# A change to a kernel

A Trainium2 kernel in raw Bass. Each change is traced through the code before it is run; then its result is given, and at the end why.

## The inputs

From the reference program:

~~~python
kernel_name = 'mk_early_fusion_d1_tok_img256_r4_139581'
~~~

The reference program's inputs, by name, type and shape:

~~~text
x: float32 [64, 64, 75, 3]
txt: float32 [64, 32, 64]
L0_tok_A: float32 [75, 75]
L0_tok_W0: float32 [3, 128]
L0_tok_b0: float32 [128]
L0_tok_g0: float32 [128]
L0_tok_be0: float32 [128]
L0_tok_m0: float32 [128]
L0_tok_v0: float32 [128]
L0_tok_W1: float32 [128, 128]
L0_tok_b1: float32 [128]
L0_tok_g1: float32 [128]
L0_tok_be1: float32 [128]
L0_tok_m1: float32 [128]
L0_tok_v1: float32 [128]
L0_tok_W2: float32 [128, 64]
L0_tok_b2: float32 [64]
L0_tok_g2: float32 [64]
L0_tok_be2: float32 [64]
L0_tok_m2: float32 [64]
L0_tok_v2: float32 [64]
L0_attn_Wq: float32 [64, 64]
L0_attn_bq: float32 [64]
L0_attn_Wk: float32 [64, 64]
L0_attn_bk: float32 [64]
L0_attn_Wv: float32 [64, 64]
L0_attn_bv: float32 [64]
L0_ffn_ln_w: float32 [64]
L0_ffn_ln_b: float32 [64]
L0_ffn_W: float32 [64, 64]
L0_ffn_b: float32 [64]
~~~

## The kernel

This version passes the check below. Parts that the changes do not touch are left out, as marked.

~~~python
from contextlib import ExitStack
import numpy as np
import concourse.bass as bass
from concourse import mybir
F32 = mybir.dt.float32
F16 = mybir.dt.float16
BF16 = mybir.dt.bfloat16
I32 = mybir.dt.int32
ALU = mybir.AluOpType
ACT = mybir.ActivationFunctionType
AX_X = mybir.AxisListType.X
RMAX = bass.bass_isa.ReduceOp.max
P = 128
B, T, V, CIN = 64, 64, 75, 3
FRAMES = B * T
C = 128
D = 64
TXT = 32
S = T + TXT
EPS = 1e-5
QUART = 4
GF = 5
GV = GF * V
PAIRS = QUART // 2
# ... lines 25 to 27 left out
HC = CHUNKS // 2 * C
GROUPS = 205
QF = GROUPS * GF
# ... lines 31 to 35 left out
FCH = 6
FR = B * S // P // FCH
# ... lines 38 to 42 left out
BANDW = sum(w for f, w in SPAN)
# ... lines 44 to 53 left out
def build(nc, x_v, txt, AT, A, W0T, W1, W2, par01, par1, par2, weights, out):
    zs = nc.dram_tensor("z_rows", [GROUPS, 2, 2, CIN, PAIRS * HC], F16, kind="Internal").ap()
    h2_dram = nc.dram_tensor("h2_rows", [B * S, D], F32, kind="Internal").ap()
    ctx = ExitStack()
    def sb(name, shape, dt=F32):
        return ctx.enter_context(nc.sbuf_tensor(name, shape, dt))
    def sem(name):
        return ctx.enter_context(nc.semaphore(name))
    with ctx:
        ps = ctx.enter_context(nc.psum_tensor("ps", [P, 8, 512], F32))
        AThi = sb("AThi", [P, BANDW], F16)
        ATlo = sb("ATlo", [P, BANDW], F16)
        abar = sb("abar", [P, GF, V])
        W0K = sb("W0K", [P, C], F16)
        W1hi = sb("W1hi", [P, C], F16)
        W1lo = sb("W1lo", [P, C], F16)
        W1s = sb("W1s", [P, C])
        negb1 = sb("negb1", [P, 1])
        W2s = sb("W2s", [P, D])
        b2row = sb("b2row", [P, D])
# ... lines 74 to 86 stand in the diff
    for half in range(2):
        eng.dma_start(zst[HALF * half:HALF * half + 4 * CIN, par],
# ... lines 89 to 95 stand in the diff
        def sem(name):
            return ctx.enter_context(nc.semaphore(name))
        XW = QUART * GF * CIN * ZF
        ZP = CIN * ZF
# ... lines 100 to 121 left out
        bpart = sb("bpart", [P, 3], F16)
        ones = sb("ones", [P, P])
# ... lines 124 to 136 left out
        chain = sem("vector_chain")
        id_made = sem("ident_made")
        var_ready = sem("var_ready")
        root_ready = sem("root_ready")
# ... lines 141 to 168 left out
        with nc.Block() as block:
# ... lines 170 to 179 left out
            def _(sp):
                for k in range(ZK):
                    if k == 2:
                        sp.wait_ge(loaded, NPAR * 16)
                    sp.dma_start(xs[:, k, :], x_v[:, k]).then_inc(x_loaded[k], 16)
                band_half(sp, 0)
                sp.wait_ge(zst_clear, 1)
                for k in range(ZK):
                    store_z(sp, z_stored[k][0], k, (0, 1), False)
                    if k < 2:
                        for stored in z_stored[0]:
                            sp.wait_ge(stored, ZSTORES * 16)
                        fetch(sp, zs, zst, zst_loaded, k, k)
            @block.scalar
            def _(act):
# ... lines 195 to 199 left out
                act.dma_start(row1[:].rearrange("p i c -> p (i c)"),
                              par1.rearrange("i c -> (i c)").partition_broadcast(P)).then_inc(loaded, 16)
                act.dma_start(row2[:].rearrange("p i c -> p (i c)"),
                              par2.rearrange("i c -> (i c)").partition_broadcast(P)).then_inc(loaded, 16)
                act.dma_start(w2[:], W2).then_inc(loaded, 16)
                def z_whole(n):
                    act.wait_ge(z_ready, n + 1)
                    k, q = divmod(n, QUART)
                    nc.scalar.activation(zf[0:ZP, k, :, q // 2, :, q % 2, :],
                                         ps[0:ZP, n % BANKS, 0:GP].rearrange("p (h t e) -> p h t e", h=2, e=HALF),
                                         ACT.Identity).then_inc(zf_done, 1)
                def roots():
                    act.wait_ge(var_ready, 3)
                    nc.scalar.activation(rc[:, 1, :], rc[:, 0, :], ACT.Sqrt).then_inc(root_ready, 1)
                    nc.scalar.activation(r1[:, 1, :], r1[:, 0, :], ACT.Sqrt).then_inc(root_ready, 1)
                    nc.scalar.activation(r2[:, 1, :], r2[:, 0, :], ACT.Sqrt).then_inc(root_ready, 1)
                def z_high(k):
                    act.wait_ge(zf_done, (k + 1) * QUART)
                    nc.scalar.activation(high(k), whole(k), ACT.Identity,
                                         scale=sz[0:ZP, :]).then_inc(zhi_done, 1)
# ... lines 220 to 227 left out
                for half in range(2):
                    act.wait_ge(band_loaded[half], len(pieces) * 16)
                nc.scalar.activation(AThi[:], band[:], ACT.Identity, scale=sc[:, 4:5]).then_inc(hi_made, 1)
                z_high(1)
                nc.scalar.activation(W1hi[:], w1[:], ACT.Identity, scale=sc[:, 7:8]).then_inc(hi_made, 1)
# ... lines 233 to 237 left out
            @block.gpsimd
            def _(pool):
                pool.memset(band[:], 0.0).then_inc(band_clear, 1)
                pool.memset(ident[:], 0.0).then_inc(id_made, 1)
                pool.wait_ge(id_made, 1)
                pool.affine_select(out=ident[:], in_=ident[:], compare_op=ALU.not_equal, fill=1.0, base=0,
                                   pattern=[[-1, P]], channel_multiplier=1).then_inc(id_made, 1)
                band_half(pool, 1)
# ... lines 246 to 251 stand in the diff
                    store_z(pool, z_stored[k][1], k, (2,), True)
            @block.vector
            def _(dve):
                done = [0]
                def link(ins):
                    done[0] += 1
                    ins.then_inc(chain, 1)
                    dve.wait_ge(chain, done[0])
                def together(steps):
                    for ins in steps:
                        ins.then_inc(chain, 1)
                    done[0] += len(steps)
                    dve.wait_ge(chain, done[0])
# ... lines 265 to 276 left out
                v_.tensor_scalar(rc[:, 0, :], cols[:, :, 4], EPS, None, ALU.add).then_inc(var_ready, 1)
                v_.tensor_scalar(r1[:, 0, :], row1[:, 4, :], EPS, None, ALU.add).then_inc(var_ready, 1)
                v_.tensor_scalar(r2[:, 0, :], row2[:, 4, :], EPS, None, ALU.add).then_inc(var_ready, 1)
                x_max(1)
                dve.wait_ge(root_ready, 3)
# ... lines 282 to 347 left out
                for i, src in enumerate((part[:, 0, :], part[:, 0, :], part[:, 1, :], part[:, 1, :], bpart[:])):
                    v_.tensor_copy(stack[:].rearrange("p (h r) -> p h r", h=2)[:, :, 3 * i:3 * i + 3],
                                   src.rearrange("p (one r) -> p one r", one=1).to_broadcast([P, 2, 3])).then_inc(stack_ready, 1)
# ... lines 351 to 364 left out
            def _(pe):
# ... lines 366 to 379 left out
                for n in range(ZN):
                    mix_input(n)
                    if n == 3:
                        pe.wait_ge(pool_filled, 1)
                        pe.wait_ge(abar_ready, 1)
                        nc.tensor.matmul(ps[:, BANKS, 0:1], ones[0:V, :], acol[:, 1:2], start=True, stop=True)
                        pe.wait_ge(loaded, NPAR * 16)
                        nc.tensor.matmul(ps[:, BANKS, 2 * C:2 * C + V], ones[0:V, :], a_rows[:], start=True, stop=True).then_inc(asum_ready, 1)
                    if n == 11:
                        pe.wait_ge(cvec_ready, 1)
                        nc.tensor.matmul(ps[:, BANKS, D:2 * D], cvec[:], w2[:], start=True, stop=True).then_inc(const_ready, 1)
                    if n == 15:
# ... lines 392 to 398 stand in the diff
        def sem(name):
            return ctx.enter_context(nc.semaphore(name))
        y0hi = sb("y0hi", [P, 2, PAIRS, 2 * HC], F16)
# ... lines 402 to 424 left out
        def steps(eng, body):
            for it in range(3):
                body(it, it % 2, (it - 1) // 2)
            with eng.Fori(1, LAST // 2 - 1) as k:
                body(k * 2 + 1, 1, k)
                body(k * 2 + 2, 0, k)
            body(LAST - 1, 1, LAST // 2 - 1)
            body(LAST, 0, LAST // 2 - 1, last=True)
# ... lines 433 to 438 left out
        with nc.Block() as block:
            @block.sync
            def _(sp):
                for pair in z_stored[1:]:
                    for stored_k in pair:
                        sp.wait_ge(stored_k, ZSTORES * 16)
                def body(it, par, pair, last=False):
                    if not isinstance(it, int) or it + 2 <= LAST:
# ... lines 447 to 452 stand in the diff
                    n = y0_unit(it, p)
                    if late(n, 1):
                        pe.wait_ge(y0f_done, n)
                        pe.wait_ge(y0lo_by_dve, n)
                    pe.wait_ge(zst_loaded[par], loads * (2 * 16))
                    for t in range(CHUNKS // 2):
                        for half in range(2):
                            rows = slice(HALF * half, HALF * half + HALF)
                            c0 = p * HC + t * C
                            last = nc.tensor.matmul(ps[:, Y0B + half, t * C:(t + 1) * C], zst[rows, par, c0:c0 + C],
                                                    W0K[rows, :], start=True, stop=True, skip_group_check=True)
# ... lines 464 to 481 left out
                def layer1(it, par, p):
# ... lines 483 to 489 left out
                    nc.tensor.matmul(o, W1lo[:], z1hi[:, par, p, :], start=False, stop=True).then_inc(y1_ready[0], 1)
# ... lines 491 to 493 left out
                    nc.tensor.matmul(ps[:, Y1B + 1, 0:GV], W1s[:], z1f[:, par, p, :], start=True, stop=True).then_inc(y1_ready[1], 1)
                layer0(0, 0, 1, 1)
                layer0(0, 0, 0, 1)
                def body(it, par, pair, last=False):
                    if not last:
                        layer0(it + 1, 1 - par, 1, pair + 2)
                    mix(it, par, 0)
                    mix(it, par, 1)
                    if not last:
                        layer0(it + 1, 1 - par, 0, pair + 2)
                    if late(it, 1):
                        layer1(it - 1, 1 - par, 1)
                    layer1(it, par, 0)
# ... lines 507 to 509 left out
            def _(act):
# ... lines 511 to 523 left out
                def body(it, par, pair, last=False):
                    if not last:
                        y0_high(it + 1, 1 - par, 1)
                    z1_high(it, par, 0)
                    if not last:
                        y0_high(it + 1, 1 - par, 0)
                    z1_high(it, par, 1)
                steps(act, body)
            @block.gpsimd
            def _(pool):
# ... lines 534 to 537 left out
                def halve(it, par, p):
# ... lines 539 to 542 left out
                    nc.gpsimd.tensor_tensor(y[:, :, U1:2 * U1], y[:, :, U1:2 * U1], y[:, :, 0:U1], ALU.add).then_inc(halved, 1)
                    pool.wait_ge(halved, n + 1)
                    nc.gpsimd.tensor_tensor(y[:, :, U2:V], y[:, :, U2:V], y[:, :, U1:U2], ALU.add).then_inc(quartered, 1)
                y0_low(0, 0, 1)
                y0_low(0, 0, 0)
                def body(it, par, pair, last=False):
                    if not last:
                        y0_low(it + 1, 1 - par, 1)
                    if late(it, 1):
                        halve(it - 1, 1 - par, 0)
                    if not last:
                        y0_low(it + 1, 1 - par, 0)
                    if late(it, 1):
                        halve(it - 1, 1 - par, 1)
# ... lines 557 to 560 left out
            def _(dve):
                def y0_low(it, par, p):
                    dve.wait_ge(y0hi_done, y0_unit(it, p) * 2 + 2)
                    nc.vector.scalar_tensor_tensor(y0lo[:, par, p, HC:2 * HC], ps[:, Y0B + 1, 0:HC], 0.0,
                                                   y0hi[:, par, p, HC:2 * HC], ALU.max, ALU.subtract).then_inc(y0lo_by_dve, 1)
                def z1_low(it, par, p):
                    dve.wait_ge(z1hi_done, pair_unit(it, p) + 1)
                    nc.vector.tensor_tensor(z1lo[:, par, p, :], ps[:, Z1B + 2 * p, 0:GV],
                                            z1hi[:, par, p, :], ALU.subtract).then_inc(z1lo_done, 1)
# ... lines 570 to 574 left out
                def pool_nodes(it, par):
                    dve.wait_ge(quartered, it * PAIRS + PAIRS)
                    nc.vector.tensor_reduce(pooledT[:, :, bass.ds(it * GF, GF)], y1[:, par, :, :, U2:V], AX_X,
                                            ALU.add).then_inc(pooled, 1)
                y0_low(0, 0, 1)
                y0_low(0, 0, 0)
                def body(it, par, pair, last=False):
                    if late(it, 1):
                        weigh(it - 1, 1 - par, 0, 1)
                    if late(it, 2):
                        pool_nodes(it - 2, par)
                    if not last:
                        y0_low(it + 1, 1 - par, 1)
                    z1_low(it, par, 0)
                    if late(it, 1):
                        weigh(it - 1, 1 - par, 1, 0)
                        weigh(it - 1, 1 - par, 1, 1)
                    if not last:
                        y0_low(it + 1, 1 - par, 0)
                    z1_low(it, par, 1)
                    weigh(it, par, 0, 0)
                steps(dve, body)
                weigh(LAST, 0, 0, 1)
                pool_nodes(LAST - 1, 1)
# ... lines 599 to 625 stand in the diff
                attend["sync"](sp)
# ... lines 627 to 773 stand in the diff
    v_ = nc.vector
    NG = 16
    GB = B // NG
    GP = GB // 2
    SCALE = float(D) ** -0.5
    def sb(name, shape, dt=F32):
        return ctx.enter_context(nc.sbuf_tensor(name, shape, dt))
    def sem(name):
        return ctx.enter_context(nc.semaphore(name))
# ... lines 783 to 787 left out
    val = sb("val", [S, B, D])
# ... lines 789 to 794 left out
    h2 = sb("h2", [S, B, D])
# ... lines 796 to 811 left out
    av_ready = sem("av_ready")
    av_done = sem("av_done")
    h2_done = sem("h2_done")
# ... lines 815 to 827 stand in the diff
        return bass.ds(g * n, n)
    def sync(sp):
        ready = 0
        for c in range(FCH):
            need = -(-(c + 1) * P * FR // (GB * S))
            with sp.Fori(ready, need) as g:
                sp.wait_ge(h2_done, g + 1)
                sp.dma_start(h2_dram.rearrange("(b s) d -> s b d", s=S)[:, grp(g)], h2[:, grp(g)]).then_inc(stored, 16)
            sp.wait_ge(stored, need * 16)
            if c >= 1:
# ... lines 838 to 844 stand in the diff
                if not isinstance(g, int) or g >= 1:
                    pool.wait_ge(hn_ready, g)
                nc.gpsimd.tensor_tensor(hc[:], h[:, grp(g), :], spread(mean[:, grp(g)], S, GB),
                                        ALU.subtract).then_inc(centred, 1)
                pool.wait_ge(centred, g + 1)
                if not isinstance(g, int) or g >= 1:
                    pool.wait_ge(hT_ready, g)
                nc.gpsimd.tensor_tensor(hn[:], hc[:], spread(rstd[:, grp(g)], S, GB), ALU.mult).then_inc(hn_ready, 1)
            if on(4):
                g = t - 4
# ... lines 855 to 862 stand in the diff
                pe.wait_ge(prT_done, g + 1)
                if not isinstance(g, int) or g >= 1:
                    pe.wait_ge(av_done, g)
                for i, j in enumerate(ORDER):
                    last = nc.tensor.matmul(ps[0:S, AV, j * D:(j + 1) * D], prT[:, i, :], val[:, bass.ds(g * GB + j, 1), :].rearrange("p one d -> p (one d)"),
                                            start=True, stop=True)
                last.then_inc(av_ready, 1)
            if on(2):
# ... lines 871 to 874 left out
                for j in ORDER:
                    half = slice(D * (j % 2), D * (j % 2) + D)
                    last = nc.tensor.matmul(ps[0:S, SC + j % 2, j // 2 * S:(j // 2 + 1) * S], qT[half, j // 2, :],
                                            kT[half, j // 2, :], start=True, stop=True)
# ... lines 879 to 900 left out
            if on(0):
                g = t
                pe.wait_ge(hn_ready, g + 1)
                if not isinstance(g, int) or g >= 1:
                    pe.wait_ge(hT_done, g)
                for i in range(GP):
# ... lines 907 to 913 stand in the diff
                g = t - 3
                act.wait_ge(prT_ready, g + 1)
                nc.scalar.activation(prT[:].rearrange("p b s -> p (b s)"), ps[0:S, PT, 0:GB * S],
                                     ACT.Identity).then_inc(prT_done, 1)
            if on(1):
                g = t - 1
                act.wait_ge(qk_ready, g + 1)
                for i, o in enumerate((qT, kT)):
                    nc.scalar.activation(o[:].rearrange("p g s -> p (g s)"), ps[:, QK, i * GP * S:(i + 1) * GP * S],
                                         ACT.Identity, bias=bqk[:, i:i + 1]).then_inc(qk_done, 1)
            if on(0):
                g = t
                act.wait_ge(hT_ready, g + 1)
                nc.scalar.activation(hT[:].rearrange("p g s -> p (g s)"), ps[:, HT, 0:GP * S],
                                     ACT.Identity).then_inc(hT_done, 1)
            if on(2):
                g = t - 2
                act.wait_ge(dif_done, g + 1)
                if not isinstance(g, int) or g >= 1:
                    act.wait_ge(den_done, g)
# ... lines 934 to 940 stand in the diff
                dve.wait_ge(av_ready, g + 1)
                dve.wait_ge(inv_done, g + 1)
                v_.tensor_tensor(h2[:, grp(g), :], ps[0:S, AV, 0:GB * D].rearrange("p (b d) -> p b d", d=D),
# ... lines 944 to 949 left out
            if on(3):
                g = t - 3
                dve.wait_ge(exp_done, g + 1)
                v_.tensor_reduce(den[:, grp(g)].rearrange("p (j i) -> p i j", i=2), pr[:].rearrange("p (i j) s -> p i j s", i=2),
                                 AX_X, ALU.add).then_inc(den_done, 1)
            if on(2):
# ... lines 956 to 959 left out
                v_.tensor_tensor(dif[:].rearrange("p (i j) s -> p i j s", i=2), scores,
                                 top[:].rearrange("p (i j one) -> p i j one", i=2, one=1).to_broadcast([S, 2, GP, S]),
                                 ALU.subtract).then_inc(dif_done, 1)
            if on(1):
                g = t - 1
                dve.wait_ge(val_ready, g + 1)
                v_.tensor_tensor(val[:, grp(g), :], ps[0:S, VB, 0:GB * D].rearrange("p (b d) -> p b d", d=D),
                                 bvrow[0:S].rearrange("p (one d) -> p one d", one=1).to_broadcast([S, GB, D]),
                                 ALU.add).then_inc(val_done, 1)
            if on(3):
# ... lines 970 to 978 stand in the diff
    TB = CH
    NG = 6
    N = ITERS * CH
    LAG = 5
    def sb(name, shape, dt=F32):
        return ctx.enter_context(nc.sbuf_tensor(name, shape, dt))
    def sem(name):
        return ctx.enter_context(nc.semaphore(name))
    x0 = sb("x0", [P, CH, W])
    th = sb("th", [P, 2, W])
    g_ = sb("g", [P, NG, CR, D])
    gn = sb("gn", [P, 2, CP, P])
    gT = sb("gT", [P, 2, CP * P])
# ... lines 992 to 1004 stand in the diff
    y0_made = sem("y0_made")
    y_ready = [sem("y_ready_by_tensor"), sem("y_ready_by_vector")]
    g_done = sem("g_done")
# ... lines 1008 to 1015 left out
    def steps(eng, body, before=None):
        for s in range(2 * CH):
            if before and s < CH:
                before(s)
            body(s, s % CH, lambda lag, s=s: s - lag >= 0, lambda lag, s=s: (s - lag) // 2 - CH // 2)
        with eng.Fori(1, ITERS - 1) as it:
            for c in range(CH):
                body(it * CH + CH + c, c, lambda lag: True, lambda lag, c=c: it * (CH // 2) + (c - lag) // 2)
        for s in range(N, N + LAG):
            body(s, s - N, lambda lag, s=s: 0 <= s - lag < N, lambda lag, s=s: (s - lag) // 2 - CH // 2)
# ... lines 1026 to 1031 left out
    def means(pairs, b):
        return pairs[:, b].rearrange("p j (i k) -> p (j i) k", i=2)[:, :, 1]
    def rows(c):
        return h2[:, c, :].rearrange("p (r d) -> p r d", d=D)
# ... lines 1036 to 1039 left out
    def sync(sp):
        for c in range(CH):
            sp.wait_ge(out_done, c + 1)
            sp.dma_start(out_rows[c], h2[:, c, :]).then_inc(stored, 16)
        sp.wait_ge(stored, CH * 16)
    def pool_root(pool, c):
        pool.wait_ge(var0_done, c + 1)
        nc.gpsimd.tensor_tensor(rs0[:, c, :], var0[:, c, :], expo[:], ALU.pow).then_inc(rs0_done, 1)
    def pool_centre(pool, c):
        pool.wait_ge(var0_done, c + 1)
# ... lines 1050 to 1058 stand in the diff
            pool_centre(pool, CENTRE_AT.index(t))
    def gpsimd(pool):
        def before(s):
            if s in LATE_STATS_AT:
                pool_root(pool, EARLY + LATE_STATS_AT.index(s))
        def body(s, c, on, half):
            if on(1):
                n, b = s - 1, (c - 1) % 2
                pool.wait_ge(var_done, n + 1)
                if late(n, 2):
                    pool.wait_ge(gn_done, n - 1)
                nc.gpsimd.tensor_tensor(rs[:, b, :], var[:, b, :], expo[:], ALU.pow).then_inc(rs_done, 1)
        steps(pool, body, before)
    def scalar(act):
        nc.scalar.activation(warm[:], ident[:, 0:1], ACT.Silu)
        def body(s, c, on, half):
            if on(0):
# ... lines 1076 to 1079 left out
                if late(s, CH + 2):
                    act.wait_ge(y_ready[c % 2], half(2) + 1)
# ... lines 1082 to 1085 left out
            if on(1):
# ... lines 1087 to 1089 left out
                else:
                    act.wait_ge(y_ready[cn % 2], half(1) + 1)
                if late(n, NG):
                    act.wait_ge(gn_done, n - NG + 1)
                nc.scalar.activation(g_[:, cn % NG].rearrange("p r d -> p (r d)"), x0[:, cn, :] if opening(n) else ps[:, cn, :],
                                     ACT.Silu).then_inc(g_done, 1)
            if on(4):
# ... lines 1097 to 1100 left out
                nc.scalar.activation(gT[:, b, :], ps[:, TB + b, :], ACT.Identity).then_inc(gT_done, 1)
        steps(act, body)
    def tensor(pe):
        def body(s, c, on, half):
            if on(5):
                n, cn, b = s - 5, (c - 5) % CH, (c - 5) % 2
                pe.wait_ge(gT_done, n + 1)
                nc.tensor.matmul(ps[:, cn, :], ones[:], brow[:], start=True, stop=False, skip_group_check=True)
                for j in range(CP):
                    last = nc.tensor.matmul(ps[:, cn, j * P:(j + 1) * P], gT[:, b, j * P:(j + 1) * P], wf,
                                            start=False, stop=(j == CP - 1), skip_group_check=True)
                last.then_inc(x_ready, 1)
            if on(0) and c % 2 == 0 and not opening(s):
                pe.wait_ge(th_done, s + 1)
                nc.tensor.matmul(ps[:, c, :], pct[:], th[:, c % 2, :], start=False, stop=True,
                                 skip_group_check=True).then_inc(y_ready[0], 1)
            if on(3):
                n, b = s - 3, (c - 3) % 2
                pe.wait_ge(gn_done, n + 1)
                if late(n, 2):
                    pe.wait_ge(gT_done, n - 1)
                for j in range(CP):
                    last = nc.tensor.transpose(ps[:, TB + b, j * P:(j + 1) * P], gn[:, b, j, :], ident[:])
                last.then_inc(gT_ready, 1)
        steps(pe, body)
# ... lines 1126 to 1145 left out
    def vector(dve):
        def before(s):
            if s in LATE_STATS_AT:
                c = EARLY + LATE_STATS_AT.index(s)
                first_statistics(dve, c)
                v_.tensor_tensor(x0[:, c, :].rearrange("p (r d) -> p r d", d=D), rows(c),
                                 spread(means(bs0, c), P, CR), ALU.subtract).then_inc(centred[1], 1)
            if s in LATE_SCALE_AT:
                c = EARLY + LATE_SCALE_AT.index(s)
                dve.wait_ge(centred[1], c - EARLY + 1)
                first_scale(dve, c)
        def body(s, c, on, half):
# ... lines 1158 to 1182 left out
    prepare = {"gpsimd": prepare_pool, "vector": prepare_vector}
    return prepare, {"sync": sync, "gpsimd": gpsimd, "tensor": tensor, "scalar": scalar, "vector": vector}
TOK = ["b", "g", "be", "m", "v"]
def kernel(**inputs):
# ... lines 1187 to 1189 left out
    frames = a["x"].reshape(FRAMES, V, CIN)[np.minimum(np.arange(QUART * QF), FRAMES - 1)]
# ... lines 1191 to 1217 left out
~~~

## The check

Each version is built for the chip and then run in the instruction-level simulator with its race detector on. The run must end, and the outputs must be finite and agree with the reference within bounds. A version can fail by a data race, a semaphore race, a deadlock, NaN or inf, wrong values, a read of memory that it has not written, or a refusal by the build. The simulator fills memory that was never written with NaN and refuses most reads of bytes that still belong to an earlier tile.

## Change 1, to the kernel above

~~~diff
--- before.py
+++ after.py
@@ -74,13 +74,31 @@
         ident = sb("ident", [P, P])
         zst = sb("z_static", [P, 2, PAIRS * HC], F16)
         pooledT = sb("pooledT", [P, QUART, QF])
+        w4 = sb("w4", [P, 4, P])
+        wcol = sb("wcol", [P, 4])
+        wrow = sb("wrow", [P, 2, D])
+        wfT = sb("wfT", [D, D])
+        h = sb("h", [S, B, D])
+        w_clear = sem("w_clear")
+        w_loaded = sem("w_loaded")
+        txt_loaded = sem("txt_loaded")
+        def load_last(eng):
+            W4, w_cols, w_rows = weights
+            eng.dma_start(h[T:S], txt.rearrange("b s d -> s b d")).then_inc(txt_loaded, 16)
+            eng.wait_ge(w_clear, 1)
+            for i in range(2):
+                half = slice(D * i, D * i + D)
+                eng.dma_start(w4[half, :, half], W4).then_inc(w_loaded, 16)
+                eng.dma_start(wcol[half, :], w_cols).then_inc(w_loaded, 16)
+            eng.dma_start(wfT[:], W4[:, 3, :]).then_inc(w_loaded, 16)
+            eng.dma_start(wrow[:].rearrange("p i d -> p (i d)"), w_rows.partition_broadcast(P)).then_inc(w_loaded, 16)
         z_stored = [(sem(f"z_stored_by_sync{k}"), sem(f"z_stored_by_pool{k}")) for k in range(ZK)]
         zst_loaded = [sem(f"z_static_loaded{i}") for i in range(2)]
         with nc.sbuf_tensor("zp", [P, ZK, 2, 2, PAIRS * HC], F16) as zp:
             setup(nc, ps, x_v, AT, A, W0T, W1, W2, par01, par1, par2, zs, zp, zst, z_stored, zst_loaded,
-                  AThi, ATlo, abar, W0K, W1hi, W1lo, W1s, negb1, W2s, b2row, ident)
-            tokenise(nc, ps, zs, zst, z_stored, zst_loaded, pooledT, AThi, ATlo, abar, W0K, W1hi, W1lo, W1s, negb1)
-        fuse(nc, ps, pooledT, h2_dram, txt, weights, W2s, b2row, ident, out)
+                  AThi, ATlo, abar, W0K, W1hi, W1lo, W1s, negb1, W2s, b2row, ident, w4, w_clear)
+            tokenise(nc, ps, zs, zst, z_stored, zst_loaded, pooledT, AThi, ATlo, abar, W0K, W1hi, W1lo, W1s, negb1, load_last)
+        fuse(nc, ps, pooledT, h2_dram, W2s, b2row, ident, w4, wcol, wrow, wfT, h, w_loaded, txt_loaded, out)
 ZSTORES = 2
 def fetch(eng, zs, zst, zst_loaded, it, par):
     src = zs[bass.ds(it, 1)].rearrange("one h w c e -> h (one w c) e")
@@ -89,7 +107,7 @@
                       src[half].rearrange("(one r) e -> one r e", one=1).to_broadcast([2, 2 * CIN, PAIRS * HC])
                       ).then_inc(zst_loaded[par], 16)
 def setup(nc, ps, x_v, AT, A, W0T, W1, W2, par01, par1, par2, zs, zp, zst, z_stored, zst_loaded,
-          AThi, ATlo, abar, W0K, W1hi, W1lo, W1s, negb1, W2s, b2row, ident):
+          AThi, ATlo, abar, W0K, W1hi, W1lo, W1s, negb1, W2s, b2row, ident, w4, w_clear):
     with ExitStack() as ctx:
         def sb(name, shape, dt=F32):
             return ctx.enter_context(nc.sbuf_tensor(name, shape, dt))
@@ -246,6 +264,7 @@
                 pool.memset(ones[:], 1.0).then_inc(pool_filled, 1)
                 pool.memset(stack[:], 0.0).then_inc(pool_filled, 1)
                 pool.memset(zst[:], 1.0).then_inc(zst_clear, 1)
+                pool.memset(w4[:], 0.0).then_inc(w_clear, 1)
                 pool.wait_ge(max_ready, 1)
                 pool.partition_all_reduce(mxa[:], mx[:], P, RMAX).then_inc(max_all, 1)
                 for k in range(ZK):
@@ -392,7 +411,7 @@
                         pe.wait_ge(stack_ready, 5)
                         pe.wait_ge(id_made, 2)
                         nc.tensor.transpose(ps[:, BANKS, C:2 * C], stack[:], ident[:]).then_inc(stack_t, 1)
-def tokenise(nc, ps, zs, zst, z_stored, zst_loaded, pooledT, AThi, ATlo, abar, W0K, W1hi, W1lo, W1s, negb1):
+def tokenise(nc, ps, zs, zst, z_stored, zst_loaded, pooledT, AThi, ATlo, abar, W0K, W1hi, W1lo, W1s, negb1, load_last):
     with ExitStack() as ctx:
         def sb(name, shape, dt=F32):
             return ctx.enter_context(nc.sbuf_tensor(name, shape, dt))
@@ -447,6 +466,7 @@
                         sp.wait_ge(y0_ready, it * PAIRS + PAIRS)
                         fetch(sp, zs, zst, zst_loaded, it + 2, par)
                 steps(sp, body)
+                load_last(sp)
             @block.tensor
             def _(pe):
                 def layer0(it, par, p, loads):
@@ -599,27 +619,25 @@
                 weigh(LAST, 0, 1, 0)
                 weigh(LAST, 0, 1, 1)
                 pool_nodes(LAST, 0)
-def fuse(nc, ps, pooledT, h2_dram, txt, weights, W2s, b2row, ident, out):
+def fuse(nc, ps, pooledT, h2_dram, W2s, b2row, ident, w4, wcol, wrow, wfT, h, w_loaded, txt_loaded, out):
     with ExitStack() as keep:
         def kept(name, shape, dt=F32):
             return keep.enter_context(nc.sbuf_tensor(name, shape, dt))
-        w4 = kept("w4", [P, 4, P])
         wq, wk, wv, wf = (w4[:, i, :] for i in range(4))
-        wcol = kept("wcol", [P, 4])
-        wrow = kept("wrow", [P, 2, D])
         bqk, bvrow = wcol[:, 0:2], wrow[:, 0, :]
         pct = kept("pct", [P, P])
         ones = kept("ones_b", [P, P], BF16)
         brow = kept("brow", [P, FW], BF16)
+        expo = kept("expo", [P, FR])
         h2r = kept("h2r", [P, FCH, FW])
         h2_loaded = keep.enter_context(nc.semaphore("h2_loaded"))
-        h = kept("h", [S, B, D])
-        mean = kept("mean", [S, B])
+        pairs = kept("bn_pairs_h", [S, B // 2, 6])
+        mean = pairs[:].rearrange("p j (i k) -> p (j i) k", i=2)[:, :, 1]
         rstd = kept("rstd", [S, B])
-        tokens(nc, ps, pooledT, txt, weights, W2s, b2row, ident, w4, wcol, wrow,
-               pct, ones, brow, h, mean, rstd)
         with nc.Block() as block:
-            prepare, last_pass = feed_forward(nc, keep, ps, h2r, h2_loaded, ident, wf, pct, ones, brow, out)
+            prepare, last_pass = feed_forward(nc, keep, ps, h2r, h2_loaded, ident, wf, pct, ones, brow, expo, out)
+            token = tokens(nc, keep, ps, pooledT, W2s, b2row, ident, w4, wcol, wrow, wfT, w_loaded, txt_loaded,
+                           pct, ones, brow, expo, h, pairs, rstd)
             attend = attention(nc, keep, ps, h2_dram, h2r, h2_loaded, ident, wq, wk, wv, bqk, bvrow, h, mean, rstd)
             @block.sync
             def _(sp):
@@ -627,147 +645,147 @@
                 last_pass["sync"](sp)
             @block.gpsimd
             def _(pool):
-                attend["gpsimd"](pool, prepare["gpsimd"])
+                token["gpsimd"](pool)
+                attend["gpsimd"](pool, token["gpsimd_step"], prepare["gpsimd"])
                 last_pass["gpsimd"](pool)
             @block.tensor
             def _(pe):
-                attend["tensor"](pe)
+                token["tensor"](pe)
+                attend["tensor"](pe, token["tensor_step"])
                 last_pass["tensor"](pe)
             @block.scalar
             def _(act):
+                token["scalar"](act)
                 attend["scalar"](act)
                 last_pass["scalar"](act)
             @block.vector
             def _(dve):
-                attend["vector"](dve, prepare["vector"])
+                token["vector"](dve)
+                attend["vector"](dve, token["vector_step"], prepare["vector"])
                 last_pass["vector"](dve)
-def tokens(nc, ps, pooledT, txt, weights, W2s, b2row, ident, w4, wcol, wrow,
-           pct, ones, brow, h, mean, rstd):
-    W4, w_cols, w_rows = weights
+def tokens(nc, ctx, ps, pooledT, W2s, b2row, ident, w4, wcol, wrow, wfT, w_loaded, txt_loaded,
+           pct, ones, brow, expo, h, pairs, rstd):
     wf, ln_w, ln_b, bf = w4[:, 3, :], wcol[:, 2:3], wcol[:, 3:4], wrow[:, 1, :]
     v_ = nc.vector
-    NT = FRAMES // P
-    TG = 4
     BG = 8
+    NT = B // BG
+    AHEAD = 3
+    MEANS = (4, 3)
+    NW = 6
     frames = pooledT[:].rearrange("p q f -> p (q f)")
-    with ExitStack() as ctx:
-        def sb(name, shape, dt=F32):
-            return ctx.enter_context(nc.sbuf_tensor(name, shape, dt))
-        def sem(name):
-            return ctx.enter_context(nc.semaphore(name))
-        halves = sb("halves", [P, P])
-        wfT = sb("wfT", [D, D])
-        lbx = sb("lbx", [D, P])
-        bres = sb("bres", [P, 2, D])
-        bpart = sb("bias_part", [P, D], BF16)
-        bs = sb("bn_parts_h", [S, B, 6])
-        st = sb("st", [S, 6, B])
-        w_clear = sem("w_clear")
-        w_loaded = sem("w_loaded")
-        txt_loaded = sem("txt_loaded")
-        chain = sem("vector_chain2")
-        tok_ready = sem("tok_ready")
-        tok_done = sem("tok_done")
-        wl_ready = sem("wl_ready")
-        mean_ready = sem("mean_ready")
-        var_ready = sem("var_ready2")
-        root_ready = sem("root_ready2")
-        with nc.Block() as block:
-            @block.sync
-            def _(sp):
-                sp.dma_start(h[T:S], txt.rearrange("b s d -> s b d")).then_inc(txt_loaded, 16)
-            @block.scalar
-            def _(act):
-                act.wait_ge(w_clear, 1)
-                for i in range(2):
-                    half = slice(D * i, D * i + D)
-                    act.dma_start(w4[half, :, half], W4).then_inc(w_loaded, 16)
-                    act.dma_start(wcol[half, :], w_cols).then_inc(w_loaded, 16)
-                act.dma_start(wfT[:], W4[:, 3, :]).then_inc(w_loaded, 16)
-                act.dma_start(wrow[:].rearrange("p i d -> p (i d)"), w_rows.partition_broadcast(P)).then_inc(w_loaded, 16)
-                act.wait_ge(var_ready, 1)
-                nc.scalar.activation(st[:, 2, :], st[:, 1, :], ACT.Sqrt).then_inc(root_ready, 1)
-            @block.vector
-            def _(dve):
-                done = [0]
-                def link(ins):
-                    done[0] += 1
-                    ins.then_inc(chain, 1)
-                    dve.wait_ge(chain, done[0])
-                v_.memset(w4[:], 0.0).then_inc(w_clear, 1)
-                link(v_.memset(halves[:], 0.0))
-                for i in range(2):
-                    link(v_.memset(halves[D * i:D * i + D, D * i:D * i + D], 1.0 / D))
-                v_.memset(ones[:], 1.0)
-                v_.tensor_scalar(pct[:], ident[:], 0.01, None, ALU.mult)
-                link(v_.memset(brow[:], 0.0))
-                dve.wait_ge(txt_loaded, 16)
-                def fold_weights():
-                    dve.wait_ge(w_loaded, 6 * 16)
-                    link(v_.tensor_scalar(wf, wf, ln_w, D ** 0.5, ALU.mult, ALU.mult))
-                    v_.tensor_copy(lbx[:], ln_b[0:D].to_broadcast([D, P])).then_inc(wl_ready, 1)
-                    dve.wait_ge(mean_ready, 1)
-                    link(v_.tensor_tensor(wf, wf, ps[:, 4, 0:P], ALU.subtract))
-                    dve.wait_ge(mean_ready, 2)
-                    link(v_.tensor_tensor(bres[:, 0, :], bf, ps[:, 5, 0:D], ALU.add))
-                    for i in range(3):
-                        r = slice(32 * i, 32 * i + 1)
-                        v_.tensor_copy(brow[r, :].rearrange("p (r d) -> p r d", d=D),
-                                       bres[r, i % 2, :].rearrange("p (one d) -> p one d", one=1).to_broadcast([1, FR, D]))
-                        if i < 2:
-                            link(v_.tensor_copy(bpart[:], bres[:, i % 2, :]))
-                            link(v_.tensor_tensor(bres[:, 1 - i % 2, :], bres[:, i % 2, :], bpart[:], ALU.subtract))
-                def finish(g):
-                    dve.wait_ge(tok_ready, g + 1)
-                    v_.tensor_tensor(h[0:T, g * BG:(g + 1) * BG, :],
-                                     ps[0:T, 2 + g % 2, :].rearrange("p (b d) -> p b d", b=BG),
-                                     b2row[0:T].rearrange("p (one d) -> p one d", one=1).to_broadcast([T, BG, D]),
-                                     ALU.add).then_inc(tok_done, 1)
-                    dve.wait_ge(tok_done, g + 1)
-                    for b in range(g * BG, (g + 1) * BG):
-                        last = v_.bn_stats(bs[:, b, :], h[:, b, :])
-                    return last
-                for g in range(NT // TG):
-                    if g == 2:
-                        fold_weights()
-                    if g >= 2:
-                        finish(g - 2)
-                finish(NT // TG - 2)
-                link(finish(NT // TG - 1))
-                v_.tensor_tensor(st[:, 0, :], bs[:, :, 1], bs[:, :, 4], ALU.add).then_inc(chain, 1)
-                v_.tensor_tensor(st[:, 5, :], bs[:, :, 2], bs[:, :, 5], ALU.add).then_inc(chain, 1)
-                done[0] += 2
-                link(v_.tensor_tensor(st[:, 3, :], bs[:, :, 1], bs[:, :, 4], ALU.subtract))
-                v_.tensor_scalar(mean[:], st[:, 0, :], 0.5, None, ALU.mult)
-                link(v_.scalar_tensor_tensor(st[:, 4, :], st[:, 3, :], D / 4.0, st[:, 3, :], ALU.mult, ALU.mult))
-                link(v_.tensor_tensor(st[:, 5, :], st[:, 5, :], st[:, 4, :], ALU.add))
-                v_.tensor_scalar(st[:, 1, :], st[:, 5, :], 1.0 / D, EPS, ALU.mult, ALU.add).then_inc(var_ready, 1)
-                dve.wait_ge(root_ready, 1)
-                inverse_root(link, v_, st[:, 2, :], st[:, 1, :], rstd[:], st[:, 4, :])
-            @block.tensor
-            def _(pe):
-                def means():
-                    pe.wait_ge(wl_ready, 1)
-                    nc.tensor.matmul(ps[:, 4, 0:P], halves[:], wf, start=True, stop=True).then_inc(mean_ready, 1)
-                    nc.tensor.matmul(ps[:, 5, 0:D], lbx[:], wfT[:], start=True, stop=True).then_inc(mean_ready, 1)
-                def make_tokens(g):
-                    if g >= 2:
-                        pe.wait_ge(tok_done, g - 1)
-                    for j in range(BG):
-                        b = g * BG + j
-                        last = nc.tensor.matmul(ps[0:T, 2 + g % 2, j * D:(j + 1) * D], frames[:, b * T:(b + 1) * T],
-                                                W2s[:], start=True, stop=True)
-                    last.then_inc(tok_ready, 1)
-                for g in range(NT // TG):
-                    make_tokens(g)
-                    if g == 1:
-                        means()
-def inverse_root(link, v_, root, x, out, tmp):
-    link(v_.reciprocal(out, root))
-    link(v_.tensor_tensor(tmp, out, out, ALU.mult))
-    link(v_.tensor_tensor(tmp, tmp, x, ALU.mult))
-    link(v_.tensor_scalar(tmp, tmp, -0.5, 1.5, ALU.mult, ALU.add))
-    link(v_.tensor_tensor(out, out, tmp, ALU.mult))
+    square = pairs[:].rearrange("p j (i k) -> p (j i) k", i=2)[:, :, 2]
+    def sb(name, shape, dt=F32):
+        return ctx.enter_context(nc.sbuf_tensor(name, shape, dt))
+    def sem(name):
+        return ctx.enter_context(nc.semaphore(name))
+    halves = sb("halves", [P, P])
+    lbx = sb("lbx", [D, P])
+    bres = sb("bres", [P, 2, D])
+    bpart = sb("bias_part", [P, D], BF16)
+    var = sb("var64_h", [S, B])
+    chain = sem("vector_chain2")
+    halves_clear = sem("halves_clear")
+    filled = sem("constants_filled")
+    pct_made = sem("pct_made")
+    tok_ready = sem("tok_ready")
+    tok_done = sem("tok_done")
+    bn_made = sem("bn_made_h")
+    var_ready = sem("var_ready2")
+    rstd_ready = sem("rstd_ready")
+    wl_ready = sem("wl_ready")
+    mean_ready = sem("mean_ready")
+    w_eight = sem("w_times_eight")
+    folded = sem("folded")
+    def bank(g):
+        return 7 - g if g < AHEAD else 7
+    def batches(g):
+        return slice(g * BG, (g + 1) * BG)
+    def make_tokens(pe, g):
+        if g >= AHEAD:
+            pe.wait_ge(tok_done, g if g > AHEAD else 1)
+        for j in range(BG):
+            b = g * BG + j
+            last = nc.tensor.matmul(ps[0:T, bank(g), j * D:(j + 1) * D], frames[:, b * T:(b + 1) * T],
+                                    W2s[:], start=True, stop=True)
+        last.then_inc(tok_ready, 1)
+    def tensor(pe):
+        for g in range(AHEAD):
+            make_tokens(pe, g)
+        pe.wait_ge(wl_ready, 1)
+        pe.wait_ge(filled, 2)
+        nc.tensor.matmul(ps[:, MEANS[0], 0:P], halves[:], wf, start=True, stop=True).then_inc(mean_ready, 1)
+        nc.tensor.matmul(ps[:, MEANS[1], 0:D], lbx[:], wfT[:], start=True, stop=True).then_inc(mean_ready, 1)
+        pe.wait_ge(w_eight, 1)
+    def tensor_step(pe, t):
+        if t == 2:
+            pe.wait_ge(folded, 1)
+            pe.wait_ge(pct_made, 1)
+        if t == 3:
+            pe.wait_ge(tok_done, AHEAD)
+        if t % 2 == 0 and 2 <= t and t // 2 + 2 < NT:
+            make_tokens(pe, t // 2 + 2)
+    def scalar(act):
+        nc.scalar.activation(pct[:], ident[:], ACT.Identity, scale=0.01).then_inc(pct_made, 1)
+        act.wait_ge(w_loaded, NW * 16)
+        nc.scalar.activation(w4[:, 0:3, :], w4[:, 0:3, :], ACT.Identity, scale=D ** 0.5).then_inc(w_eight, 1)
+    def gpsimd(pool):
+        pool.memset(expo[:], -0.5)
+        pool.memset(ones[:], 1.0)
+        pool.memset(brow[:], 0.0)
+        pool.memset(halves[:], 0.0).then_inc(halves_clear, 1)
+        pool.wait_ge(halves_clear, 1)
+        for i in range(2):
+            pool.memset(halves[D * i:D * i + D, D * i:D * i + D], 1.0 / D).then_inc(filled, 1)
+        pool.wait_ge(filled, 2)
+    def gpsimd_step(pool, t):
+        if t % 2 == 0 and t // 2 < NT:
+            g = t // 2
+            pool.wait_ge(var_ready, g + 1)
+            nc.gpsimd.tensor_tensor(rstd[:, batches(g)], var[:, batches(g)], expo[0:S, 0:BG], ALU.pow).then_inc(rstd_ready, 1)
+            pool.wait_ge(rstd_ready, g + 1)
+    def finish(dve, g):
+        dve.wait_ge(tok_ready, g + 1)
+        v_.tensor_tensor(h[0:T, batches(g), :], ps[0:T, bank(g), :].rearrange("p (b d) -> p b d", b=BG),
+                         b2row[0:T].rearrange("p (one d) -> p one d", one=1).to_broadcast([T, BG, D]),
+                         ALU.add).then_inc(tok_done, 1)
+        dve.wait_ge(tok_done, g + 1)
+        for j in range(g * BG // 2, (g + 1) * BG // 2):
+            last = v_.bn_stats(pairs[:, j, :], h[:, 2 * j:2 * j + 2, :].rearrange("p i d -> p d i"))
+        last.then_inc(bn_made, 1)
+        dve.wait_ge(bn_made, g + 1)
+        v_.tensor_scalar(var[:, batches(g)], square[:, batches(g)], D * EPS, None, ALU.add).then_inc(var_ready, 1)
+    def vector(dve):
+        done = [0]
+        def link(ins):
+            done[0] += 1
+            ins.then_inc(chain, 1)
+            dve.wait_ge(chain, done[0])
+        def fold_weights():
+            dve.wait_ge(w_loaded, NW * 16)
+            link(v_.tensor_scalar(wf, wf, ln_w, D ** 0.5, ALU.mult, ALU.mult))
+            v_.tensor_copy(lbx[:], ln_b[0:D].to_broadcast([D, P])).then_inc(wl_ready, 1)
+            dve.wait_ge(mean_ready, 1)
+            link(v_.tensor_tensor(wf, wf, ps[:, MEANS[0], 0:P], ALU.subtract))
+            dve.wait_ge(mean_ready, 2)
+            link(v_.tensor_tensor(bres[:, 0, :], bf, ps[:, MEANS[1], 0:D], ALU.add))
+            dve.wait_ge(filled, 2)
+            for i in range(3):
+                r = slice(32 * i, 32 * i + 1)
+                last = v_.tensor_copy(brow[r, :].rearrange("p (r d) -> p r d", d=D),
+                                      bres[r, i % 2, :].rearrange("p (one d) -> p one d", one=1).to_broadcast([1, FR, D]))
+                if i < 2:
+                    link(v_.tensor_copy(bpart[:], bres[:, i % 2, :]))
+                    link(v_.tensor_tensor(bres[:, 1 - i % 2, :], bres[:, i % 2, :], bpart[:], ALU.subtract))
+            last.then_inc(folded, 1)
+        dve.wait_ge(txt_loaded, 16)
+        for g in range(2):
+            finish(dve, g)
+        fold_weights()
+    def vector_step(dve, t):
+        if t % 2 == 1 and (t + 3) // 2 < NT:
+            finish(dve, (t + 3) // 2)
+    return {"tensor": tensor, "tensor_step": tensor_step, "scalar": scalar, "gpsimd": gpsimd, "gpsimd_step": gpsimd_step,
+            "vector": vector, "vector_step": vector_step}
 def spread(ap, rows, n):
     return ap.rearrange("p (n one) -> p n one", one=1).to_broadcast([rows, n, D])
 def attention(nc, ctx, ps, h2_dram, h2r, h2_loaded, ident, wq, wk, wv, bqk, bvrow, h, mean, rstd):
@@ -815,13 +833,11 @@
     stored = sem("h2_stored")
     HT, QK, VB, SC, PT, AV = 0, 1, 2, 3, 5, 6
     ORDER = [j for i in range(2) for j in range(i, GB, 2)]
-    def steps(eng, body, after=None):
-        for t in range(4):
-            body(t, lambda lag, t=t: t - lag >= 0)
-        with eng.Fori(4, 10) as t:
-            body(t, lambda lag: True)
-        for t in range(10, NG + 4):
-            body(t, lambda lag, t=t: t - lag < NG)
+    def steps(eng, body, before=None, after=None):
+        for t in range(NG + 4):
+            if before:
+                before(eng, t)
+            body(t, lambda lag, t=t: 0 <= t - lag < NG)
             if after:
                 after(eng, t)
     def grp(g, n=GB):
@@ -838,7 +854,7 @@
                 sp.wait_ge(h2_loaded, c * 16)
             sp.dma_start(h2r[:, c, :], h2_dram.rearrange("(c p n) d -> c p (n d)", c=FCH, p=P)[c]).then_inc(h2_loaded, 16)
             ready = need
-    def gpsimd(pool, prepare):
+    def gpsimd(pool, token, prepare):
         def body(t, on):
             if on(0):
                 g = t
@@ -855,8 +871,8 @@
                 pool.wait_ge(av_done, g + 1)
                 nc.gpsimd.tensor_tensor(h2[:, grp(g), :], h2[:, grp(g), :], h[:, grp(g), :],
                                         ALU.add).then_inc(h2_done, 1)
-        steps(pool, body, prepare)
-    def tensor(pe):
+        steps(pool, body, token, prepare)
+    def tensor(pe, token):
         def body(t, on):
             if on(4):
                 g = t - 4
@@ -907,7 +923,7 @@
                     last = nc.tensor.transpose(ps[:, HT, i * S:(i + 1) * S],
                                                hn[:, 2 * i:2 * i + 2, :].rearrange("p b d -> p (b d)"), ident[0:S, 0:S])
                 last.then_inc(hT_ready, 1)
-        steps(pe, body)
+        steps(pe, body, token)
     def scalar(act):
         def body(t, on):
             if on(3):
@@ -934,7 +950,7 @@
                 nc.scalar.activation(pr[:].rearrange("p b s -> p (b s)"), dif[:].rearrange("p b s -> p (b s)"),
                                      ACT.Exp, scale=SCALE).then_inc(exp_done, 1)
         steps(act, body)
-    def vector(dve, prepare):
+    def vector(dve, token, prepare):
         def body(t, on):
             if on(4):
                 g = t - 4
@@ -970,9 +986,9 @@
                 g = t - 3
                 dve.wait_ge(den_done, g + 1)
                 v_.reciprocal(inv[:, grp(g)], den[:, grp(g)]).then_inc(inv_done, 1)
-        steps(dve, body, prepare)
+        steps(dve, body, token, prepare)
     return {"sync": sync, "gpsimd": gpsimd, "tensor": tensor, "scalar": scalar, "vector": vector}
-def feed_forward(nc, ctx, ps, h2, h2_loaded, ident, wf, pct, ones, brow, out):
+def feed_forward(nc, ctx, ps, h2, h2_loaded, ident, wf, pct, ones, brow, expo, out):
     v_ = nc.vector
     CH, CR, W = FCH, FR, FW
     CP = CR // 2
@@ -992,13 +1008,11 @@
     bs, bs0 = (sb(f"bn_pairs{i}", [P, n, CP, 6]) for i, n in enumerate((2, CH)))
     var, var0 = (sb(f"var64_{i}", [P, n, CR]) for i, n in enumerate((2, CH)))
     rs, rs0 = (sb(f"rs_{i}", [P, n, CR]) for i, n in enumerate((2, CH)))
-    expo = sb("expo", [P, CR])
     warm = sb("warm", [P, 1])
     bn0 = sem("bn_done0")
     var0_done = sem("var_done0")
     rs0_done = sem("rs_done0")
     centred = [sem("centred0_by_pool"), sem("centred0_by_vector")]
-    expo_made = sem("expo_made")
     x0_ready = sem("x0_ready")
     x_ready = sem("x_ready")
     th_done = sem("th_done")
@@ -1050,9 +1064,6 @@
         nc.gpsimd.tensor_tensor(x0[:, c, :].rearrange("p (r d) -> p r d", d=D), rows(c),
                                 spread(means(bs0, c), P, CR), ALU.subtract).then_inc(centred[0], 1)
     def prepare_pool(pool, t):
-        if t == 10:
-            pool.memset(expo[:], -0.5).then_inc(expo_made, 1)
-            pool.wait_ge(expo_made, 1)
         if t in STATS_AT:
             pool_root(pool, STATS_AT.index(t))
         if t in CENTRE_AT:
~~~

### Trace

1. Hunks in order.
- Outer scope gains `w4`, `wcol`, `wrow`, `wfT`, `h`, semaphores `w_clear`, `w_loaded`, `txt_loaded`, and `load_last`.
- `setup`: signature; Pool adds `memset(w4)` raising `w_clear`.
- `tokenise`: SP calls `load_last` after its loop.
- `fuse`: `expo` and `pairs` kept, `mean` a strided view of `pairs`; `tokens` loses its own Block and joins the attention Block.
- `tokens` rewritten: banks 7, 6, 5 for tokens, 4 and 3 for means; `rstd` by `pow` on Pool; `w4[:, 0:3]` scaled by 8; memsets move to Pool.
- Attention `steps`: unrolled over t = 0..19, with a `before` hook.
- `feed_forward`: local `expo` and `expo_made` removed.

2. Space. `h` is 64·64·4 = 16384 B per partition; `w4` 2048, `wrow` 512, `wfT` 256, `wcol` 16. About 19 KiB now lives through `setup` and `tokenise`. The other tensors there are in lines left out, so no total can be formed.

3. Loads. `eng.wait_ge(w_clear, 1)` precedes the DMAs into `w4`, and the memset raises it on completion. Increments of `w_loaded`: 2·2 + 2 = 6 DMAs, 96 = `NW * 16`. Every wait asks for the full 96. `txt_loaded` has one DMA and DVE waits for 16. Pool reads `h[T:S]` only behind `var_ready`, which follows that wait.

4. Weights. ACT scales `w4[:, 0:3, :]` after `w_loaded`; DVE writes `wf = w4[:, 3, :]`: disjoint columns. PE passes `pe.wait_ge(w_eight, 1)` before attention. The means matmuls wait for `wl_ready` and `filled` 2. DVE's rewrite of `wf` waits for `mean_ready` 1, the matmul that read it. `bqk` on ACT follows ACT's own `w_loaded` wait; `bvrow` on DVE follows `fold_weights`.

5. Arithmetic. `var = square + D*EPS`, so `rstd = (64(var+eps))^-0.5`, the true value over 8; wq, wk and wv carry the 8 back, and the biases are added after the matmul. `"p i d -> p d i"` interleaves two batches, so the even and odd halves of `bn_stats` give one batch each; the old code combined fields 1, 4 as means and 2, 5 as squared sums, matching indices 1 and 2 of each triple. Consistent, provided `hn` feeds only the projections.

6. Token schedule. PE makes g = 0, 1, 2 in banks 7, 6, 5; then t = 2, 4, 6, 8, 10 make g = 3..7 in bank 7. DVE finishes g = 0, 1 first, then g = 2..7 at t = 1, 3, .., 11.
- g = 3 waits `tok_done` 1: g = 0 has left bank 7.
- g = 4 waits 4: finish(3), DVE t = 3, needs `tok_ready` 4 from PE t = 2.
- g = 7 waits 7: finish(6) at DVE t = 9, PE at t = 10.
Each dependency points to an earlier t. No cycle there.

7. Banks shared with attention: HT 0, QK 1, VB 2, SC 3 and 4, PT 5, AV 6.
- SC is first written at t = 2, behind `pe.wait_ge(folded, 1)`; the reads of banks 4 and 3 are linked before `folded`.
- PT is first written at t = 3, behind `pe.wait_ge(tok_done, AHEAD)` = 3, finish(2)'s read of bank 5.
- AV at t = 4 needs finish(1), covered by the same 3.
- Bank 7 in the last pass: TB + 1 = 7, written behind `gn_done` from DVE, whose own `tok_done` 8 wait came long before.

8. `rstd`, `mean`, `h` on Pool. Attention group t covers batches 4t..4t+3, token group t // 2. At even t Pool waits `var_ready` g + 1, computes, waits `rstd_ready` g + 1. t = 0 and 1 use g = 0; t = 14 and 15 use g = 7. Pool at t = 4 needs finish(2) from DVE t = 1. `var_ready` follows `bn_made` and `tok_done`, so `h` and `mean` are complete. `expo[0:S, 0:BG]` fits: FR = 6144/128/6 = 8.

9. The Pool memsets without increments: `expo`, `ones`, `brow`. Is each ordered before its reader? The only signals come from later instructions:
`pool.memset(halves[:], 0.0).then_inc(halves_clear, 1)`, `pool.wait_ge(halves_clear, 1)`, then `filled`.
The readers rely on those: Pool's `pow` reads `expo` after `pool.wait_ge(filled, 2)`; DVE writes `brow` rows 0, 32, 64 after `dve.wait_ge(filled, 2)`; PE reads `ones` after `pe.wait_ge(filled, 2)`.
The Trainium skill, "GPSIMD Engine Reference", warns that consecutive Pool instructions are no barrier between Q7 cores. It also states that GPSIMD instructions complete only when all eight cores have finished reads and writes, and "TensorE: Matmul & The Clock Gate" calls GPSIMD strict FIFO per Q7. All four memsets span 128 partitions, so each core finishes its share of the first three before its share of `halves[:]`. `halves_clear` therefore rises with every core past all three, and `filled` comes after the wait on it. The order holds on this reasoning; whether the detector credits an earlier instruction to a later one's increment the Trainium skill does not say. The removed `expo_made` was the explicit form of this edge.

10. Semaphore meanings. `filled` gets two increments and every wait asks for 2. `mean_ready` comes from matmuls, which complete in program order. `tok_done`, `bn_made`, `var_ready`, `rstd_ready` each have one producer engine, with the first, second and fourth waited on at once by the producer. `var_ready`: finish(g+1) raises it only after its `tok_done` and `bn_made` waits, with instructions in between on DVE's in-order queue.

11. DVE neighbours. `folded` hangs on the third `brow` copy; the first two are each followed by linked instructions. The third writes row 64, disjoint. i = 0 reads `bres[0, 0]`, and i = 1 overwrites `bres[:, 0]` after three links. `bn_stats` calls write disjoint `pairs[:, j]`; `bn_made` on the last guards the read of `square`. `pct` reaches PE via `pct_made`.

12. Removed Block. Its end ordered `halves`, `rstd`, `mean`, `pct`, `ones`, `brow` and banks 2 to 5 before attention; steps 4 to 11 find a wait for each but bank 2, which `tokens` no longer uses. `prepare` now runs for every t, not only t ≥ 10; `STATS_AT` and `CENTRE_AT` are not printed. Operands: Pool touches SBUF only, each DVE op has at most one PSUM input, the `halves` memsets start at partitions 0 and 64.

13. Weighing. No fault certain on every schedule was found. Open risks: SBUF growth of 19 KiB in the early phases, which cannot be summed, and the unsignalled Pool memsets. The riskiest new access is the `pow` read of `expo`, with DVE's write of `brow` beside it; `pool.wait_ge(halves_clear, 1)` followed by the `filled` waits closes both. The version is expected to pass, with a reported data race the next most likely result.

Verdict before the run: it passes the check (chance of passing: 62 in 100).

### Result

The version passed the check.

## Why change 1 passed

A near version failed with a data race:

~~~text
PsumBankConflict: PSUM bank conflict (core 0): DVE READ(ps) and the earlier PE WRITE(ps) both use PSUM bank 4, partitions 0-31, and nothing orders them: the earlier instruction is PE instruction #18990 and engine DVE is only synchronized with PE instructions through #18989.
Prior Instruction I-2373 :  PE Matmult out=[dt.float32@ps_set+2176:[[4096, 128], [1, 64]]] in=[dt.float32@wfT_set:[[64, 64], [1, 64]], dt.float32@lbx_set:[[128, 64], [1, 128]]] start_tensor_calc=True stop_tensor_calc=True tile_size=(64, 128) tile_position=(0, 0)  update:S[mean_ready]++1
[cut]
~~~

From that version to this one:

~~~diff
--- before.py
+++ after.py
@@ -671,5 +671,5 @@
     NT = B // BG
     AHEAD = 3
-    MEANS = 4
+    MEANS = (4, 3)
     NW = 6
     frames = pooledT[:].rearrange("p q f -> p (q f)")
@@ -714,6 +714,6 @@
         pe.wait_ge(wl_ready, 1)
         pe.wait_ge(filled, 2)
-        nc.tensor.matmul(ps[:, MEANS, 0:P], halves[:], wf, start=True, stop=True).then_inc(mean_ready, 1)
-        nc.tensor.matmul(ps[:, MEANS, P:P + D], lbx[:], wfT[:], start=True, stop=True).then_inc(mean_ready, 1)
+        nc.tensor.matmul(ps[:, MEANS[0], 0:P], halves[:], wf, start=True, stop=True).then_inc(mean_ready, 1)
+        nc.tensor.matmul(ps[:, MEANS[1], 0:D], lbx[:], wfT[:], start=True, stop=True).then_inc(mean_ready, 1)
         pe.wait_ge(w_eight, 1)
     def tensor_step(pe, t):
@@ -766,7 +766,7 @@
             v_.tensor_copy(lbx[:], ln_b[0:D].to_broadcast([D, P])).then_inc(wl_ready, 1)
             dve.wait_ge(mean_ready, 1)
-            link(v_.tensor_tensor(wf, wf, ps[:, MEANS, 0:P], ALU.subtract))
+            link(v_.tensor_tensor(wf, wf, ps[:, MEANS[0], 0:P], ALU.subtract))
             dve.wait_ge(mean_ready, 2)
-            link(v_.tensor_tensor(bres[:, 0, :], bf, ps[:, MEANS, P:P + D], ALU.add))
+            link(v_.tensor_tensor(bres[:, 0, :], bf, ps[:, MEANS[1], 0:D], ALU.add))
             dve.wait_ge(filled, 2)
             for i in range(3):
~~~

The weak point is the pair of means matmuls in `tensor(pe)`, issued back to back, each raising `mean_ready`. DVE passes `dve.wait_ge(mean_ready, 1)` and reads the first result while the second matmul may still be writing.

The near version put both results in bank 4. The message names I-2373, the `lbx`/`wfT` matmul, at offset 2176 = 4·512 + 128, which is `ps[:, MEANS, P:P + D]`. The DVE read is not named. It is likely the subtract from `ps[:, MEANS, 0:P]`, since DVE was synchronized through #18989, one short of #18990.

The rule comes from the Trainium skill, "PSUM — Partial Sum Buffer": two engines on one bank and quadrant at once collide even on disjoint columns. The message agrees.

`MEANS = (4, 3)` keeps this version right. The read behind count 1 touches bank 4 only, the second matmul writes bank 3, and bank 3 is read behind `dve.wait_ge(mean_ready, 2)`. The earlier kernel had the same waits and was protected by separate banks, 4 and 5; bank 5 now holds token group 2. Banks 3 and 4 return to the scores only after `pe.wait_ge(folded, 1)`. On the chip: not run.

The trace in hindsight. Steps 6 and 7 carried the forecast by ordering each bank reuse. The read behind `mean_ready` 1 was never tested against the second matmul: step 1 lists banks 4 and 3, step 4 closes only the rewrite of `wf`, and step 13 ranks the `expo` read as riskiest instead.

The result settles the space doubt of step 2 (19216 bytes fit) and shows that the detector accepts the unsignalled memsets of step 9; it settles nothing about the chip. Step 5's `bn_stats` fields were inferred, now supported by the values. Step 7's first write of PT and step 12's `STATS_AT` rested on left-out lines.

To carry over. When PSUM banks are reassigned and consecutive matmuls raise one semaphore, check each read that waits for a partial count against the bank of every later matmul that can still be in flight; disjoint columns of one bank and quadrant do not separate them.
